# A change to a kernel

A Trainium2 kernel in Tile. Each change is traced through the code before it is run; then its result is given, and at the end why.

## The inputs

From the reference program:

~~~python
kernel_name = 'mk_seq_preln_d2_jaxref_r4_1acac3'
~~~

The reference program's inputs, by name, type and shape:

~~~text
L0_attn_x: float32 [4, 2048, 256]
L0_attn_ln1_w: float32 [256]
L0_attn_mu_r: float32 [256]
L0_attn_mu_k: float32 [256]
L0_attn_mu_v: float32 [256]
L0_attn_mu_w: float32 [256]
L0_attn_mu_g: float32 [256]
L0_attn_Wr: float32 [256, 256]
L0_attn_Wk: float32 [256, 256]
L0_attn_Wv: float32 [256, 256]
L0_attn_Wg: float32 [256, 256]
L0_attn_Wo: float32 [256, 256]
L0_attn_w0: float32 [256]
L0_attn_wA: float32 [256, 64]
L0_attn_wB: float32 [64, 256]
L0_attn_u: float32 [16, 16]
L0_attn_gn_w: float32 [16, 16]
L0_attn_gn_b: float32 [16, 16]
L0_attn_ln2_w: float32 [256]
L0_attn_ffn_w1: float32 [256, 1024]
L0_attn_ffn_w2: float32 [1024, 256]
L0_ffn_shared_up: float32 [2, 128, 256]
L0_ffn_shared_down: float32 [2, 256, 128]
L0_ffn_routed_up: float32 [16, 128, 256]
L0_ffn_routed_down: float32 [16, 256, 128]
L0_ffn_router_w: float32 [16, 256]
L1_attn_W_in: float32 [1024, 256]
L1_attn_W_conv: float32 [512, 1, 4]
L1_attn_b_conv: float32 [512]
L1_attn_W_x: float32 [32, 512]
L1_attn_W_dt: float32 [512, 512]
L1_attn_b_dt: float32 [512]
L1_attn_W_out: float32 [256, 512]
L1_attn_A_log: float32 [512, 16]
L1_attn_D: float32 [512]
L1_ffn_router_w0: float32 [256, 32]
L1_ffn_wg0: float32 [32, 256, 128]
L1_ffn_wu0: float32 [32, 256, 128]
L1_ffn_wd0: float32 [32, 128, 256]
L1_ffn_router_w1: float32 [256, 32]
L1_ffn_wg1: float32 [32, 256, 128]
L1_ffn_wu1: float32 [32, 256, 128]
L1_ffn_wd1: float32 [32, 128, 256]
~~~

## The kernel

This version passes the check below. Parts that the changes do not touch are left out, as marked.

~~~python
from contextlib import nullcontext
import numpy as np
import concourse.bacc as bacc
import concourse.bass as bass
import concourse.tile as tile
from concourse import mybir
from concourse._compat import with_exitstack
from concourse.bass_utils import run_bass_kernel_spmd
F32 = mybir.dt.float32
I32 = mybir.dt.int32
AF = mybir.ActivationFunctionType
ALU = mybir.AluOpType
AX = mybir.AxisListType
PSUM = bass.MemoryType.PSUM
DRAM = bass.MemoryType.DRAM
P = 128
D = 256
KC = D // P
TC = 512
S = TC // P
HD = 16
NFF = 1024
E0, K0, SH0 = 16, 4, 2
DI, NS, NCONV = 512, 16, 4
G = DI // P
E1, K1 = 32, 2
EPS_LN = 1e-5
EPS_RMS = 1e-6
C_ID, C_BLK, C_CEN, C_AVG, C_TRI, C_ONE = (i * P for i in range(6))
# ... lines 30 to 33 left out
QB = 32
NC = P // QB
# ... lines 36 to 38 left out
M_CONV, M_BC, M_BD, M_D, M_A = 0, 16, 20, 24, 28
# ... lines 40 to 45 left out
class Common:
    def __init__(self, tc, pool, consts):
# ... lines 48 to 50 left out
        self.eps = pool.tile([P, 3], F32, name="eps_sb")
        for i, v in enumerate((EPS_LN, EPS_RMS, 1.0)):
            self.nc.vector.memset(self.eps[:, i : i + 1], v)
        self.ident = self.c[:, C_ID : C_ID + P]
    def mat(self, col):
        return self.c[:, col : col + P]
    def stats(self, pool, xt):
        nc = self.nc
        st = pool.tile([P, S, 6], F32, name="bn_st")
        mv = pool.tile([P, S, 2], F32, name="bn_mv")
        for s in range(S):
            nc.vector.bn_stats(st[:, s, :], xt[:, s, :])
            nc.vector.bn_aggr(mv[:, s, :], st[:, s, :])
        return mv
    def rsqrt(self, pool, v, which, name):
        r = pool.tile([P, S], F32, name=name)
        self.nc.scalar.activation(r, v, AF.Sqrt, bias=self.eps[:, which : which + 1])
        self.nc.vector.reciprocal(r, r)
        return r
# ... lines 70 to 75 left out
    def to_features(self, psum, tok, put):
        for kc in range(KC):
            pt = psum.tile([P, TC], F32, tag="mm", name="pt")
            for s in range(S):
                self.nc.tensor.transpose(
                    pt[:, s * P : (s + 1) * P], tok[:, s, kc * P : (kc + 1) * P], self.ident
                )
            put(kc, pt)
@with_exitstack
def rwkv_phase(ctx, tc, cm, nb, nt, x_in, x_out, w):
    nc = tc.nc
    wp = ctx.enter_context(tc.tile_pool(name="a_w", bufs=1))
    p1 = ctx.enter_context(tc.tile_pool(name="a_1", bufs=1))
    p2 = ctx.enter_context(tc.tile_pool(name="a_2", bufs=2))
    sm = ctx.enter_context(tc.tile_pool(name="a_s", bufs=3))
    psum = ctx.enter_context(tc.tile_pool(name="a_ps", bufs=4, space=PSUM))
    pacc = ctx.enter_context(tc.tile_pool(name="a_acc", bufs=2, space=PSUM))
    dram = ctx.enter_context(tc.tile_pool(name="a_dr", bufs=3, space=DRAM))
# ... lines 94 to 112 left out
    state = wp.tile([P, nb, KC, HD], F32, name="a_state")
    nc.vector.memset(state, 0.0)
    def col(v, kc):
        return vec[:, v + kc : v + kc + 1]
    def project(name, xm, put):
        for mc in range(KC):
            pp = psum.tile([P, TC], F32, tag="mm", name=f"p_{name}")
            for kc in range(KC):
                nc.tensor.matmul(
                    pp, sq[name][:, kc, mc * P : (mc + 1) * P], xm[:, kc, :],
                    start=(kc == 0), stop=(kc == KC - 1),
                )
            put(mc, pp)
    def front(b, t):
        xt = p2.tile([P, S, D], F32, name="a_x")
        nc.sync.dma_start(xt, x_in(b, t).rearrange("(s p) d -> p s d", p=P))
        mv = cm.stats(sm, xt)
        rs = cm.rsqrt(sm, mv[:, :, 1], 0, "a_rs")
# ... lines 131 to 134 left out
        xn = p2.tile([P, S, D], F32, name="a_xn")
# ... lines 136 to 166 left out
        pl = psum.tile([P, TC], F32, tag="mm", name="p_lora")
        for kc in range(KC):
# ... lines 169 to 174 left out
            pw = psum.tile([P, TC], F32, tag="mm", name="p_w")
            nc.tensor.matmul(pw, wb[:, mc * P : (mc + 1) * P], tw, start=True, stop=True)
            nc.scalar.activation(d[:, mc, :], pw, AF.Exp, bias=col(V_W0, mc))
        nc.scalar.activation(d, d, AF.Exp, scale=-1.0)
        return xt, xn, r, k, v, d, g, vd
    JB, JS = 8, 4
    def back(b, t, xt, xn, r, k, v, d, g, vd):
        acc = pacc.tile([P, KC, TC], F32, tag="acc", name="a_acc")
        for half in range(KC):
# ... lines 184 to 215 left out
        for half in range(KC):
# ... lines 217 to 220 left out
            pb = psum.tile([P, TC], F32, tag="mm", name="p_bonus")
            nc.tensor.matmul(pb, cm.mat(C_BLK), ruk, start=True, stop=True)
            nc.vector.tensor_tensor(ruk, pb, v[:, half, :], ALU.mult)
            oh = o[:, half, :]
            nc.vector.tensor_tensor(oh, acc[:, half, :], ruk, ALU.add)
            pc = psum.tile([P, TC], F32, tag="mm", name="p_cen")
            nc.tensor.matmul(pc, cm.mat(C_CEN), oh, start=True, stop=True)
            s2 = p2.tile([P, TC], F32, name="a_s2")
            nc.scalar.activation(s2, pc, AF.Square)
            pv = psum.tile([P, TC], F32, tag="mm", name="p_var")
            nc.tensor.matmul(pv, cm.mat(C_AVG), s2, start=True, stop=True)
            nc.scalar.activation(s2, pv, AF.Sqrt, bias=cm.eps[:, 0:1])
            nc.vector.reciprocal(s2, s2)
            nc.vector.tensor_tensor(oh, pc, s2, ALU.mult)
            nc.vector.tensor_scalar(oh, oh, col(V_GNW, half), col(V_GNB, half), ALU.mult, ALU.add)
            nc.vector.tensor_tensor(oh, oh, g[:, half, :], ALU.mult)
        po = pacc.tile([P, S, D], F32, tag="acc", name="a_po")
        for s in range(S):
            for kc in range(KC):
                nc.tensor.matmul(
                    po[:, s, :], o[:, kc, s * P : (s + 1) * P], sq["Wo"][:, kc, :],
                    start=(kc == 0), stop=(kc == KC - 1),
                )
        x1 = p1.tile([P, S, D], F32, name="a_x1")
        nc.vector.tensor_tensor(x1, po, xn, ALU.add)
        mv = cm.stats(sm, x1)
        ms = sm.tile([P, S], F32, name="a_ms")
        nc.vector.tensor_tensor(ms, mv[:, :, 0], mv[:, :, 0], ALU.mult)
        nc.vector.tensor_tensor(ms, ms, mv[:, :, 1], ALU.add)
        rs = cm.rsqrt(sm, ms, 1, "a_rs")
        h2n = p1.tile([P, S, D], F32, name="a_h2n")
        for s in range(S):
            nc.vector.tensor_scalar_mul(h2n[:, s, :], x1[:, s, :], rs[:, s : s + 1])
        h2 = p1.tile([P, KC, TC], F32, name="a_h2")
        cm.to_features(
            psum, h2n,
            lambda kc, pt: nc.scalar.activation(h2[:, kc, :], pt, AF.Copy, scale=col(V_LN2, kc)),
        )
        nc.gpsimd.tensor_tensor(x1, x1, xt, ALU.add)
        a = p1.tile([P, NFF // P, TC], F32, name="a_act")
        for fc in range(NFF // P):
            pf = psum.tile([P, TC], F32, tag="mm", name="p_f1")
            for kc in range(KC):
                nc.tensor.matmul(
                    pf, w1[:, kc, fc * P : (fc + 1) * P], h2[:, kc, :],
                    start=(kc == 0), stop=(kc == KC - 1),
                )
            nc.scalar.activation(a[:, fc, :], pf, AF.Gelu)
        pf = pacc.tile([P, S, D], F32, tag="acc", name="a_pf")
# ... lines 270 to 275 left out
        nc.vector.tensor_tensor(x1, pf, x1, ALU.add)
        nc.sync.dma_start(x_out(b, t).rearrange("(s p) d -> p s d", p=P), x1)
    pipeline(nb, nt, front, back)
def pipeline(nb, nt, front, back):
    ahead = None
    for t in range(nt):
        for b in range(nb):
            got = front(b, t)
            if ahead is not None:
                back(*ahead)
            ahead = (b, t, *got)
    back(*ahead)
@with_exitstack
def moe_phase(ctx, tc, cm, nb, nt, x_in, x_out, w, beside=None):
    nc = tc.nc
    ne = SH0 + E0
    wp = ctx.enter_context(tc.tile_pool(name="b_w", bufs=1))
    p2 = ctx.enter_context(tc.tile_pool(name="b_2", bufs=2))
    p3 = ctx.enter_context(tc.tile_pool(name="b_3", bufs=3))
    sm = ctx.enter_context(tc.tile_pool(name="b_s", bufs=3))
    psum = ctx.enter_context(tc.tile_pool(name="b_ps", bufs=4, space=PSUM))
    pacc = ctx.enter_context(tc.tile_pool(name="b_acc", bufs=2, space=PSUM))
    dram = ctx.enter_context(tc.tile_pool(name="b_dr", bufs=3, space=DRAM))
    router = wp.tile([P, KC, E0], F32, name="b_router")
    nc.scalar.dma_start(router, w["router"].rearrange("(c p) e -> p c e", p=P))
    up = wp.tile([P, ne, KC, P], F32, name="b_up")
    nc.scalar.dma_start(up, w["up"].rearrange("e (c p) m -> p e c m", p=P))
    down = wp.tile([P, ne, D], F32, name="b_down")
    nc.scalar.dma_start(down, w["down"].rearrange("e p d -> p e d"))
    def front(b, t):
        if beside is not None:
            beside(b, t)
        xt = p2.tile([P, S, D], F32, name="b_x")
        nc.sync.dma_start(xt, x_in(b, t).rearrange("(s p) d -> p s d", p=P))
        mv = cm.stats(sm, xt)
        rs = cm.rsqrt(sm, mv[:, :, 1], 0, "b_rs")
        xn = p2.tile([P, S, D], F32, name="b_xn")
        cm.normalize(xn, xt, mv, rs)
        y = p2.tile([P, KC, TC], F32, name="b_y")
        cm.to_features(psum, xn, lambda kc, pt: nc.scalar.copy(y[:, kc, :], pt))
        pl = psum.tile([P, S, E0], F32, tag="mm", name="p_logit")
        for s in range(S):
            for kc in range(KC):
                nc.tensor.matmul(
                    pl[:, s, :], y[:, kc, s * P : (s + 1) * P], router[:, kc, :],
                    start=(kc == 0), stop=(kc == KC - 1),
                )
        prob = softmax(nc, sm, pl, S, E0, "b_prob")
        left = sm.tile([P, S, E0], F32, name="b_left")
        nc.vector.tensor_copy(left, prob)
        for _ in range(K0):
            _, hot = first_max(cm, sm, left, S, E0, "b_hot")
            nc.vector.scalar_tensor_tensor(left, hot, -4.0, left, ALU.mult, ALU.add)
        gate = sm.tile([P, S, E0], F32, name="b_gate")
        nc.vector.scalar_tensor_tensor(gate, left, -1.0, prob, ALU.is_lt, ALU.mult)
        pg = psum.tile([E0, TC], F32, tag="mm", name="p_gate")
        for s in range(S):
            nc.tensor.transpose(pg[:, s * P : (s + 1) * P], gate[:, s, :], cm.ident)
        gt = sm.tile([E0, TC], F32, name="b_gt")
        nc.scalar.copy(gt, pg)
        gd = dram.tile([E0, TC], F32, name="b_gd")
        nc.sync.dma_start(gd, gt)
        return xt, y, gd
    GB = 4
    def back(b, t, xt, y, gd):
        acc = pacc.tile([P, S, D], F32, tag="acc", name="b_acc")
        def down_proj(e, act):
            for s in range(S):
                nc.tensor.matmul(
                    acc[:, s, :], act[:, s * P : (s + 1) * P], down[:, e, :],
                    start=(e == 0 and s % 2 == 0), stop=(e == ne - 1), skip_group_check=True,
                )
        ahead = None
        for e in range(ne):
            r = e - SH0
            if r >= 0 and r % GB == 0:
                gb = p2.tile([P, GB, TC], F32, name="b_gb")
                nc.sync.dma_start(
                    gb.rearrange("p e t -> p (e t)"), bcast_dram(gd[r : r + GB, :], P)
                )
            pu = psum.tile([P, TC], F32, tag="mm", name="p_up")
            for kc in range(KC):
                nc.tensor.matmul(
                    pu, up[:, e, kc, :], y[:, kc, :], start=(kc == 0), stop=(kc == KC - 1)
                )
            act = p3.tile([P, TC], F32, name="b_act")
            nc.scalar.activation(act, pu, AF.Gelu)
            if r >= 0:
                nc.vector.tensor_tensor(act, act, gb[:, r % GB, :], ALU.mult)
            if ahead is not None:
                down_proj(*ahead)
            ahead = (e, act)
        down_proj(*ahead)
        xo = p2.tile([P, S, D], F32, name="b_xo")
        nc.vector.tensor_tensor(xo, acc, xt, ALU.add)
        nc.sync.dma_start(x_out(b, t).rearrange("(s p) d -> p s d", p=P), xo)
    pipeline(nb, nt, front, back)
def softmax(nc, pool, logits, n, ne, name):
    mx = pool.tile([P, n], F32, name=f"{name}_mx")
    nc.vector.tensor_reduce(mx, logits, AX.X, ALU.max)
    p = pool.tile([P, n, ne], F32, tag=name, name=name)
    nc.vector.tensor_tensor(p, logits, mx.unsqueeze(2).to_broadcast([P, n, ne]), ALU.subtract)
    nc.scalar.activation(p, p, AF.Exp)
    nc.vector.tensor_reduce(mx, p, AX.X, ALU.add)
    nc.vector.reciprocal(mx, mx)
    nc.vector.tensor_tensor(p, p, mx.unsqueeze(2).to_broadcast([P, n, ne]), ALU.mult)
    return p
def first_max(cm, pool, v, n, ne, name):
    nc = cm.nc
    hot = pool.tile([P, n, ne], F32, name=name)
    m = pool.tile([P, n], F32, name=f"{name}_m")
    i = pool.tile([P, n], F32, name=f"{name}_i")
    iota = cm.c[:, C_IOTA : C_IOTA + ne].unsqueeze(1).to_broadcast([P, n, ne])
    nc.vector.tensor_reduce(m, v, AX.X, ALU.max)
    nc.vector.tensor_tensor(hot, v, m.unsqueeze(2).to_broadcast([P, n, ne]), ALU.is_equal)
    nc.vector.scalar_tensor_tensor(hot, hot, -64.0, iota, ALU.mult, ALU.add)
    nc.vector.tensor_reduce(i, hot, AX.X, ALU.min)
    nc.vector.tensor_tensor(hot, hot, i.unsqueeze(2).to_broadcast([P, n, ne]), ALU.is_equal)
    return m, hot
@with_exitstack
def mamba_phase(ctx, tc, cm, nb, nt, x_in, x_out, xn_out, logits, w):
    nc = tc.nc
    wp = ctx.enter_context(tc.tile_pool(name="c_w", bufs=1))
# ... lines 399 to 404 stand in the diff
    pacc = ctx.enter_context(tc.tile_pool(name="c_acc", bufs=1, space=PSUM))
    dram = ctx.enter_context(tc.tile_pool(name="c_dr", bufs=3, space=DRAM))
    NM = NS // NC
    vec = wp.tile([P, M_END], F32, name="c_vec")
    nc.scalar.dma_start(vec, w["mvec"])
    red = wp.tile([P, QB], F32, name="c_red")
    nc.scalar.dma_start(red, w["consts"][:, C_RED:C_END])
    win = wp.tile([P, KC, 2 * DI], F32, name="c_win")
    nc.scalar.dma_start(win, w["W_in"].rearrange("(c p) n -> p c n", p=P))
    wx = wp.tile([P, G, NS], F32, name="c_wx")
    nc.scalar.dma_start(wx, w["W_x"].rearrange("(c p) n -> p c n", p=P))
    wdt = wp.tile([P, G, DI], F32, name="c_wdt")
    nc.scalar.dma_start(wdt, w["W_dt"].rearrange("(c p) n -> p c n", p=P))
    wout = wp.tile([P, G, D], F32, name="c_wout")
    nc.scalar.dma_start(wout, w["W_out"].rearrange("(c p) n -> p c n", p=P))
    router = wp.tile([P, KC, 2 * E1], F32, name="c_router")
    nc.scalar.dma_start(router, w["router1"].rearrange("(c p) n -> p c n", p=P))
    am = wp.tile([P, G * NS], F32, name="c_A")
    nc.scalar.activation(am, vec[:, M_A : M_A + G * NS], AF.Exp)
    nc.vector.tensor_scalar_mul(am, am, -1.0)
    one = wp.tile([P, 2], F32, name="c_one")
    nc.vector.memset(one[:, 0:1], 1.0)
    nc.vector.memset(one[:, 1:2], -1.0)
    ones = cm.mat(C_ONE)[0:1, 0:1].to_broadcast([1, TC])
    bdt = wp.tile([1, DI], F32, name="c_bdt")
    nc.scalar.dma_start(bdt, w["b_dt"])
    dd_w = wp.tile([P, G, P], F32, name="c_Dw")
    for g in range(G):
        nc.vector.tensor_scalar_mul(dd_w[:, g, :], cm.ident, vec[:, M_D + g : M_D + g + 1])
    past = wp.tile([P, nb, G, NCONV - 1], F32, name="c_past")
    nc.vector.memset(past, 0.0)
    state = wp.tile([P, nb, G, NM, NC], F32, name="c_state")
# ... lines 437 to 585 stand in the diff
def grouped_phase(ctx, tc, cm, nt, x_in, xn_in, logits, xs, x_out, w):
    nc = tc.nc
    nblk = blocks(nt)
    keep = ctx.enter_context(tc.tile_pool(name="d_k", bufs=1))
    wnp = ctx.enter_context(tc.tile_pool(name="d_wn", bufs=nt // S))
    dram = ctx.enter_context(tc.tile_pool(name="d_dr", bufs=1, space=DRAM))
    wn = []
    for q in range(nt // S):
        wn.append(wnp.tile([P, S, D], F32, name="d_wn"))
        nc.scalar.dma_start(wn[q], xn_in(q).rearrange("(s p) d -> p s d", p=P))
    pos = [keep.tile([P, 2 * nt], I32, name=f"d_pos{k}") for k in range(K1)]
    wgt = [keep.tile([P, 2 * nt], F32, name=f"d_wgt{k}") for k in range(K1)]
    owner = keep.tile([1, 2, nblk], I32, name="d_owner")
    route(tc, cm, nt, nblk, logits, pos, wgt, owner)
    for g in range(2):
        for i in range(nt):
            for k in range(K1):
                put = nc.gpsimd.indirect_dma_start(
                    out=xs[g][:],
                    out_offset=bass.IndirectOffsetOnAxis(
                        ap=pos[k][:, g * nt + i : g * nt + i + 1], axis=0
                    ),
                    in_=wn[i // S][:, i % S, :],
                    in_offset=None,
                )
                if i + k > 0:
                    tc.declare_no_dep(put.ins, group=f"put{g}", reason="rows are distinct")
                tc.add_to_no_dep_group(f"put{g}", put.ins)
    accp = ctx.enter_context(tc.tile_pool(name="d_a", bufs=1))
    acc = accp.tile([P, nt, D], F32, name="d_acc")
    for q in range(nt // S):
        nc.scalar.dma_start(
            acc[:, q * S : (q + 1) * S, :], x_in(q).rearrange("(s p) d -> p s d", p=P)
        )
    p2 = ctx.enter_context(tc.tile_pool(name="d_2", bufs=2))
    p3 = ctx.enter_context(tc.tile_pool(name="d_3", bufs=3))
    wp = ctx.enter_context(tc.tile_pool(name="d_w", bufs=2 * S))
    yp = ctx.enter_context(tc.tile_pool(name="d_y", bufs=8))
    psum = ctx.enter_context(tc.tile_pool(name="d_ps", bufs=4, space=PSUM))
    pacc = ctx.enter_context(tc.tile_pool(name="d_acc", bufs=2, space=PSUM))
    ys = [dram.tile([nblk * P, D], F32, name=f"d_ys{g}") for g in range(2)]
    loads = []
    def hidden(g, q):
        xb = p3.tile([P, S, D], F32, name="d_xb")
        nc.sync.dma_start(
            xb, xs[g][q * S * P : (q + 1) * S * P, :].rearrange("(s p) d -> p s d", p=P)
        )
        ws = []
        for j in range(S):
            i = q * S + j
            ws.append(wp.tile([P, 6 * P], F32, name="d_wb"))
            with tc.issue_after(loads[-1].ins) if loads else nullcontext():
                e = nc.sync.value_load(owner[0:1, g, i : i + 1], min_val=0, max_val=E1 - 1)
            loads.append(
                nc.sync.dma_start(
                    ws[j], w[f"experts{g}"][bass.ds(e, 1), :, :].rearrange("o p n -> p (o n)")
                )
            )
        xt = p2.tile([P, KC, TC], F32, name="d_xt")
        cm.to_features(psum, xb, lambda kc, pt: nc.vector.tensor_copy(xt[:, kc, :], pt))
        pg, pu = (psum.tile([P, TC], F32, tag="mm", name=f"p_{n}") for n in ("gate", "up"))
        for j in range(S):
            cols = slice(j * P, (j + 1) * P)
            for m, pp in enumerate((pg, pu)):
                for kc in range(KC):
                    c = (m * KC + kc) * P
                    nc.tensor.matmul(
                        pp[:, cols], ws[j][:, c : c + P], xt[:, kc, cols],
                        start=(kc == 0), stop=(kc == KC - 1),
                    )
        h = p2.tile([P, TC], F32, name="d_h")
        nc.scalar.activation(h, pg, AF.Silu)
        nc.vector.tensor_tensor(h, h, pu, ALU.mult)
        return h, ws
    def finish(g, q, h, ws):
        po = pacc.tile([P, S, D], F32, name="p_down")
        for j in range(S):
            nc.tensor.matmul(
                po[:, j, :], h[:, j * P : (j + 1) * P], ws[j][:, 4 * P : 6 * P],
                start=True, stop=True,
            )
        yb = p2.tile([P, S, D], F32, name="d_yb")
        nc.scalar.copy(yb, po)
# ... lines 669 to 671 left out
    def combine(g, i):
        for k in range(K1):
            c = g * nt + i
            y = yp.tile([P, D], F32, name="d_y")
            nc.gpsimd.indirect_dma_start(
# ... lines 677 to 679 left out
                in_offset=bass.IndirectOffsetOnAxis(ap=pos[k][:, c : c + 1], axis=0),
            )
            nc.vector.scalar_tensor_tensor(
                acc[:, i, :], y, wgt[k][:, c : c + 1], acc[:, i, :], ALU.mult, ALU.add
# ... lines 684 to 697 left out
    for i in range(nt):
        combine(1, i)
        if i % S == S - 1:
            q = i // S
            nc.sync.dma_start(
                x_out(q).rearrange("(s p) d -> p s d", p=P), acc[:, q * S : (q + 1) * S, :]
            )
@with_exitstack
def route(ctx, tc, cm, nt, nblk, logits, pos, wgt, owner):
    nc = tc.nc
    n = 2 * nt
    pool = ctx.enter_context(tc.tile_pool(name="r_1", bufs=1))
    psum = ctx.enter_context(tc.tile_pool(name="r_ps", bufs=4, space=PSUM))
    lg = pool.tile([P, 2, nt, E1], F32, tag="r_a", name="r_lg")
    for g in range(2):
        nc.sync.dma_start(lg[:, g, :, :], logits[:, :, g * E1 : (g + 1) * E1])
    prob = softmax(nc, pool, lg.rearrange("p g i e -> p (g i) e"), n, E1, "r_prob")
    hots = []
    for k in range(K1):
        top, hot = first_max(cm, pool, prob, n, E1, f"r_hot{k}")
        hots.append(hot)
        nc.vector.tensor_scalar_mul(wgt[k], top, 0.5)
        if k + 1 < K1:
            nc.vector.scalar_tensor_tensor(prob, hot, -4.0, prob, ALU.mult, ALU.add)
    both = pool.tile([P, n, E1], F32, tag="r_b", name="r_both")
    nc.vector.tensor_tensor(both, hots[0], hots[1], ALU.add)
    row = pool.tile([P, n, E1], F32, tag="r_a", name="r_row")
    tot = pool.tile([P, 2 * E1, nt], F32, tag="r_prob", name="r_tot")
    m = min(TC // E1, nt)
    for c in range(0, n, m):
        pr = psum.tile([P, m, E1], F32, name="p_rank")
        src = both[:, c : c + m, :].rearrange("p i e -> p (i e)")
        nc.tensor.matmul(
            pr.rearrange("p i e -> p (i e)"), cm.mat(C_TRI), src, start=True, stop=True
        )
        nc.scalar.copy(row[:, c : c + m, :], pr)
        pt = psum.tile([P, m, E1], F32, name="p_tot")
        nc.tensor.matmul(
            pt.rearrange("p i e -> p (i e)"), cm.mat(C_ONE), src, start=True, stop=True
        )
        g, i = c // nt, c % nt
        nc.scalar.copy(
            tot[:, g * E1 : (g + 1) * E1, i : i + m].rearrange("p e i -> p i e"), pt
        )
    go = pool.tile([P, 2 * E1, nt], F32, name="r_go")
    nc.vector.memset(go, 1.0)
    nc.vector.memset(go[:, :, 0:1], 0.0)
    upto = pool.tile([P, 2 * E1, nt], F32, name="r_upto")
    nc.vector.tensor_tensor_scan(
        upto.rearrange("p e i -> p (e i)"), go.rearrange("p e i -> p (e i)"),
        tot.rearrange("p e i -> p (e i)"), 0.0, ALU.mult, ALU.add,
# ... lines 749 to 751 left out
    nc.vector.tensor_tensor(
        go, upto[:, :, nt - 1 : nt].to_broadcast([P, 2 * E1, nt]),
        first.unsqueeze(1).to_broadcast([P, 2 * E1, nt]), ALU.is_gt,
    )
    nb = pool.tile([P, 2 * E1], F32, name="r_nb")
    nc.vector.tensor_reduce(nb, go, AX.X, ALU.add)
    ends = pool.tile([P, 2 * E1], F32, name="r_ends")
    for g in range(2):
        e = slice(g * E1, (g + 1) * E1)
        nc.vector.tensor_tensor_scan(
            ends[:, e], cm.mat(C_ONE)[:, :E1], nb[:, e], 0.0, ALU.mult, ALU.add
# ... lines 763 to 770 left out
    for g in range(2):
        rows = row[:, g * nt : (g + 1) * nt, :]
# ... lines 773 to 790 left out
def layers(tc, nb, nt, w, out):
# ... lines 792 to 795 left out
    rows = blocks(tiles) * P
    with (
        tc.tile_pool(name="const", bufs=1) as pool,
        tc.tile_pool(name="between", bufs=1, space=DRAM) as dram,
    ):
        cm = Common(tc, pool, w["consts"])
# ... lines 802 to 806 left out
        x1, x2, x3, xn = (chunks(name) for name in ("x1", "x2", "x3", "xn"))
        logits = dram.tile([P, tiles, 2 * E1], F32, name="logits_dr")
        xs = [dram.tile([rows, D], F32, name=f"xs{g}_dr") for g in range(2)]
# ... lines 810 to 879 left out
def kernel(**inputs):
# ... lines 881 to 884 left out
    args = {
# ... lines 886 to 895 left out
~~~

## The check

Each version is built for the chip and then run in the instruction-level simulator with its race detector on. The run must end, and the outputs must be finite and agree with the reference within bounds. A version can fail by a data race, a semaphore race, a deadlock, NaN or inf, wrong values, a read of memory that it has not written, or a refusal by the build. The simulator fills memory that was never written with NaN and refuses most reads of bytes that still belong to an earlier tile. Tile gives a tile its slot at its first write; tiles of one tag take their slots in the order in which the code first writes them, while other ready work may be reordered; a deadlock over slots is found when the kernel is built.

## Change 1, to the kernel above

~~~diff
--- before.py
+++ after.py
@@ -399,6 +399,7 @@
     p1 = ctx.enter_context(tc.tile_pool(name="c_1", bufs=1))
     p2 = ctx.enter_context(tc.tile_pool(name="c_2", bufs=2))
     p3 = ctx.enter_context(tc.tile_pool(name="c_3", bufs=3))
+    p4 = ctx.enter_context(tc.tile_pool(name="c_4", bufs=4))
     sm = ctx.enter_context(tc.tile_pool(name="c_s", bufs=3))
     psum = ctx.enter_context(tc.tile_pool(name="c_ps", bufs=3, space=PSUM))
     pda = ctx.enter_context(tc.tile_pool(name="c_pda", bufs=4, space=PSUM))
@@ -437,149 +438,321 @@
     nc.vector.memset(state, 0.0)
     def col(v, i):
         return vec[:, v + i : v + i + 1]
-    def normalized(xt, name):
-        mv = cm.stats(sm, xt)
-        rs = cm.rsqrt(sm, mv[:, :, 1], 0, "c_rs")
-        sh = sm.tile([P, S], F32, name="c_sh")
+    def rows(ap):
+        return ap.rearrange("(s p) d -> p s d", p=P)
+    def moments(mv, name):
+        rs = sm.tile([P, S], F32, name=f"{name}_rs")
+        nc.scalar.activation(rs, mv[:, :, 1], AF.Ln, bias=cm.eps[:, 0:1])
+        nc.scalar.activation(rs, rs, AF.Exp, scale=-0.5)
+        return rs
+    def shift(mv, rs, name):
+        sh = sm.tile([P, S], F32, name=f"{name}_sh")
         nc.vector.scalar_tensor_tensor(sh, mv[:, :, 0], -1.0, rs, ALU.mult, ALU.mult)
-        out = p1.tile([P, S, D], F32, tag="c_n", name=name)
-        for s in range(S):
-            nc.scalar.activation(
-                out[:, s, :], xt[:, s, :], AF.Identity, bias=sh[:, s : s + 1],
-                scale=rs[:, s : s + 1],
-            )
+        return sh
+    def normal(out, x, s, rs, sh):
+        nc.scalar.activation(
+            out[:, s, :], x[:, s, :], AF.Identity, bias=sh[:, s : s + 1], scale=rs[:, s : s + 1]
+        )
+    def transposes(x, kc):
+        pt = psum.tile([P, TC], F32, tag="mm", name="pt")
+        for s in range(S):
+            nc.tensor.transpose(
+                pt[:, s * P : (s + 1) * P], x[:, s, kc * P : (kc + 1) * P], cm.ident
+            )
+        return pt
+    def copies(name, src, n, over):
+        out = p2.tile([P, n, TC], F32, name=name)
+        ap = bass.AP(
+            src.tensor, src.offset, [[over[0] * TC, NC], [over[1] * TC, QB], [1, n * TC]]
+        )
+        nc.sync.dma_start(out.rearrange("p n t -> p (n t)"), ap)
         return out
-    def front(b, t):
-        xt = p2.tile([P, S, D], F32, name="c_x")
-        nc.sync.dma_start(xt, x_in(b, t).rearrange("(s p) d -> p s d", p=P))
-        xn = normalized(xt, "c_xn")
-        z = p1.tile([P, KC, TC], F32, name="c_z")
-        cm.to_features(psum, xn, lambda kc, pt: nc.scalar.copy(z[:, kc, :], pt))
-        def project(n):
+    STEPS = G * NS
+    AHEAD = STEPS + 16
+    H = NCONV - 1
+    plan = {}
+    def at(step, fn, *args):
+        plan.setdefault(step, []).append((fn, args))
+    def front(n, c):
+        b, t = n % nb, n // nb
+        f = n * STEPS - AHEAD
+        def load():
+            c["x"] = p3.tile([P, S, D], F32, name="c_x")
+            nc.sync.dma_start(c["x"], rows(x_in(b, t)))
+            c["st"] = sm.tile([P, S, 6], F32, name="bn_st")
+            c["mv"] = sm.tile([P, S, 2], F32, name="bn_mv")
+        def stats(s):
+            nc.vector.bn_stats(c["st"][:, s, :], c["x"][:, s, :])
+            nc.vector.bn_aggr(c["mv"][:, s, :], c["st"][:, s, :])
+        def scale():
+            c["rs"] = moments(c["mv"], "c")
+        def move():
+            c["sh"] = shift(c["mv"], c["rs"], "c")
+            c["xn"] = p1.tile([P, S, D], F32, tag="c_n", name="c_xn")
+        def turn(kc):
+            c["pt"] = transposes(c["xn"], kc)
+        def turned(kc):
+            if kc == 0:
+                c["z"] = p1.tile([P, KC, TC], F32, tag="c_z", name="c_z")
+            nc.scalar.copy(c["z"][:, kc, :], c["pt"])
+        def project(i):
             pp = psum.tile([P, TC], F32, tag="mm", name="p_in")
             for kc in range(KC):
                 nc.tensor.matmul(
-                    pp, win[:, kc, n * P : (n + 1) * P], z[:, kc, :],
+                    pp, win[:, kc, i * P : (i + 1) * P], c["z"][:, kc, :],
                     start=(kc == 0), stop=(kc == KC - 1),
                 )
-            return pp
-        H = NCONV - 1
-        xs = p2.tile([P, G, TC], F32, name="c_xs")
-        for g in range(G):
+            c["pp"] = pp
+        def taken(g):
             xc = p2.tile([P, TC + H], F32, name="c_xc")
             nc.scalar.copy(xc[:, 0:H], past[:, b, g, :])
-            pp = project(g)
-            nc.scalar.copy(xc[:, H : TC + H], pp)
+            nc.scalar.copy(xc[:, H : TC + H], c["pp"])
+            cv = psum.tile([P, TC], F32, tag="mm", name="p_cv")
+            nc.scalar.activation(cv, c["pp"], AF.Copy, scale=col(M_CONV, g * NCONV + H))
             nc.scalar.copy(past[:, b, g, :], xc[:, TC : TC + H])
-            cv = psum.tile([P, TC], F32, tag="mm", name="p_cv")
-            nc.scalar.activation(cv, pp, AF.Copy, scale=col(M_CONV, g * NCONV + H))
+            c["xc"], c["cv"] = xc, cv
+        def conv(g, i):
+            if g == i == 0:
+                c["xs"] = p2.tile([P, G, TC], F32, name="c_xs")
+            out = c["xs"][:, g, :] if i == H - 1 else c["cv"]
+            nc.vector.scalar_tensor_tensor(
+                out, c["xc"][:, i : TC + i], col(M_CONV, g * NCONV + i), c["cv"],
+                ALU.mult, ALU.add,
+            )
+        def silu_x():
+            for g in range(G):
+                nc.scalar.activation(
+                    c["xs"][:, g, :], c["xs"][:, g, :], AF.Silu, bias=col(M_BC, g)
+                )
+            nc.scalar.preload_act_table_set("natural_log_exp_and_others")
+        def taken_res(g):
+            if g == 0:
+                c["res"] = p2.tile([P, G, TC], F32, name="c_res")
+            nc.scalar.copy(c["res"][:, g, :], c["pp"])
+        def silu_res():
+            for g in range(G):
+                nc.scalar.activation(c["res"][:, g, :], c["res"][:, g, :], AF.Silu)
+            nc.scalar.preload_act_table_set("natural_log_exp_and_others")
+        def b_of():
+            pb = psum.tile([NS, TC], F32, tag="mm", name="p_B")
+            for g in range(G):
+                nc.tensor.matmul(
+                    pb, wx[:, g, :], c["xs"][:, g, :], start=(g == 0), stop=(g == G - 1)
+                )
+            c["pb"] = pb
+        def b_out():
+            bt = p1.tile([NS, TC], F32, name="c_bt")
+            nc.scalar.copy(bt, c["pb"])
+            c["bd"] = dram.tile([NS, TC], F32, name="c_bd")
+            nc.scalar.dma_start(c["bd"], bt)
+        def b_in():
+            c["bb"] = copies("c_bb", c["bd"][:, :], NM, (NM, 0))
+        def dt_of(g, half):
+            if half == 0:
+                c["pd", g] = psum.tile([P, TC], F32, tag="mm", name="p_dt")
+            for k in range(2 * half, 2 * half + 2):
+                nc.tensor.matmul(
+                    c["pd", g], wdt[:, k, g * P : (g + 1) * P], c["xs"][:, k, :],
+                    start=(k == 0), stop=False,
+                )
+            if half == 1:
+                nc.tensor.matmul(
+                    c["pd", g], bdt[:, g * P : (g + 1) * P], ones, start=False, stop=True
+                )
+        def soft(g, i):
+            if i == 0:
+                c["e", g] = p2.tile([P, TC], F32, name="c_e")
+                nc.scalar.activation(c["e", g], c["pd", g], AF.Abs)
+            elif i == 1:
+                nc.scalar.activation(c["e", g], c["e", g], AF.Exp, scale=-1.0)
+            elif i == 2:
+                c["up"] = p1.tile([P, TC], F32, name="c_up")
+                nc.scalar.activation(c["up"], c["e", g], AF.Identity, bias=one[:, 0:1])
+            elif i == 3:
+                c["ln"] = p1.tile([P, TC], F32, name="c_ln")
+                nc.scalar.activation(c["ln"], c["up"], AF.Ln)
+            else:
+                nc.scalar.activation(c["up"], c["up"], AF.Identity, bias=one[:, 1:2])
+        def logs(g):
+            nc.gpsimd.tensor_tensor(c["e", g], c["e", g], c["up"], ALU.subtract)
+            nc.gpsimd.tensor_tensor(c["e", g], c["e", g], c["ln"], ALU.add)
+        def dt(g):
+            c["dt", g] = p2.tile([P, TC], F32, name="c_dt")
+            nc.vector.scalar_tensor_tensor(
+                c["dt", g], c["pd", g], 0.0, c["e", g], ALU.max, ALU.add
+            )
+        def dx(g):
+            c["dx", g] = p2.tile([P, TC], F32, name="c_dx")
+            nc.gpsimd.tensor_tensor(c["dx", g], c["dt", g], c["xs"][:, g, :], ALU.mult)
+        def put(g, k):
+            if g == k == 0:
+                c["sd"] = dram.tile([G, 2, QB, NC, TC], F32, name="c_sd")
+            nc.scalar.dma_start(
+                c["sd"][g, k].rearrange("i q t -> q i t"), c[("dt", "dx")[k], g]
+            )
+        at(f - 12, load)
+        for s in range(S):
+            at(f + s, stats, s)
+        at(f + 5, scale)
+        at(f + 6, move)
+        for s in range(S):
+            at(f + 8 + s // 2, lambda s=s: normal(c["xn"], c["x"], s, c["rs"], c["sh"]))
+        for kc in range(KC):
+            at(f + 11 + 3 * kc, turn, kc)
+            at(f + 13 + 3 * kc, turned, kc)
+        for g in range(G):
+            k = f + 18 + 3 * g
+            at(k, project, g)
+            at(k + 2, taken, g)
             for i in range(H):
-                nc.vector.scalar_tensor_tensor(
-                    cv, xc[:, i : TC + i], col(M_CONV, g * NCONV + i), cv, ALU.mult, ALU.add
-                )
-            nc.scalar.activation(xs[:, g, :], cv, AF.Silu, bias=col(M_BC, g))
-        res = p2.tile([P, G, TC], F32, name="c_res")
+                at(k + 3 + i, conv, g, i)
+        at(f + 34, silu_x)
         for g in range(G):
-            nc.scalar.activation(res[:, g, :], project(G + g), AF.Silu)
-        pb = psum.tile([NS, TC], F32, tag="mm", name="p_B")
+            at(f + 30 + 3 * g, project, G + g)
+            at(f + 32 + 3 * g, taken_res, g)
+        at(f + 46, silu_res)
+        at(f + 42, b_of)
+        at(f + 46, b_out)
+        at(f + 54, b_in)
         for g in range(G):
-            nc.tensor.matmul(pb, wx[:, g, :], xs[:, g, :], start=(g == 0), stop=(g == G - 1))
-        bt = p1.tile([NS, TC], F32, name="c_bt")
-        nc.scalar.copy(bt, pb)
-        bd = dram.tile([NS, TC], F32, name="c_bd")
-        nc.scalar.dma_start(bd, bt)
-        sd = dram.tile([G, 2, QB, NC, TC], F32, name="c_sd")
-        for g in range(G):
-            pd = psum.tile([P, TC], F32, tag="mm", name="p_dt")
-            for c in range(G):
-                nc.tensor.matmul(
-                    pd, wdt[:, c, g * P : (g + 1) * P], xs[:, c, :],
-                    start=(c == 0), stop=False,
-                )
+            k = f + 44 + 6 * g
+            at(k, dt_of, g, 0)
+            at(k + 2, dt_of, g, 1)
+            for i in range(5):
+                at(k + 6 + i, soft, g, i)
+            at(k + 11, logs, g)
+            at(k + 14, dt, g)
+            at(k + 15, dx, g)
+            at(k + 16, put, g, 0)
+            at(k + 19, put, g, 1)
+    def back(n, c):
+        b, t = n % nb, n // nb
+        f = n * STEPS
+        def steps_in(g):
+            c["dtr", g] = copies("c_dtr", c["sd"][g, 0], NC, (0, NC))
+        def inputs_in(g):
+            c["dxr", g] = copies("c_dxr", c["sd"][g, 1], NC, (0, NC))
+        def enter(g, m):
+            c["u", g, m] = p4.tile([P, NC, TC], F32, name="c_u")
+            nc.gpsimd.tensor_tensor(
+                c["u", g, m], c["dxr", g],
+                c["bb"][:, m : m + 1, :].to_broadcast([P, NC, TC]), ALU.mult,
+            )
+        def decay(i):
+            g, q = i // NS, i % NC
+            c["da", i] = pda.tile([P, TC], F32, name="c_da")
+            nc.scalar.activation(
+                c["da", i], c["dtr", g][:, q, :], AF.Exp, scale=am[:, i : i + 1]
+            )
+        def scan(i):
+            g, m, q = i // NS, i % NS // NC, i % NC
+            u = c["u", g, m][:, q, :]
+            nc.vector.tensor_tensor_scan(
+                u, c["da", i], u, state[:, b, g, m, q : q + 1], ALU.mult, ALU.add
+            )
+        def keep(g, m):
+            nc.scalar.copy(state[:, b, g, m, :], c["u", g, m][:, :, TC - 1])
+        def begin(g):
+            c["acc"] = pacc.tile([P, TC], F32, name="p_y")
             nc.tensor.matmul(
-                pd, bdt[:, g * P : (g + 1) * P], ones, start=False, stop=True
-            )
-            dt = p2.tile([P, TC], F32, name="c_dt")
-            e = p2.tile([P, TC], F32, name="c_e")
-            nc.scalar.activation(e, pd, AF.Abs)
-            nc.scalar.activation(e, e, AF.Exp, scale=-1.0)
-            up = p1.tile([P, TC], F32, name="c_up")
-            nc.scalar.activation(up, e, AF.Identity, bias=one[:, 0:1])
-            ln = p1.tile([P, TC], F32, name="c_ln")
-            nc.scalar.activation(ln, up, AF.Ln)
-            nc.scalar.activation(up, up, AF.Identity, bias=one[:, 1:2])
-            nc.gpsimd.tensor_tensor(e, e, up, ALU.subtract)
-            nc.gpsimd.tensor_tensor(e, e, ln, ALU.add)
-            nc.vector.scalar_tensor_tensor(dt, pd, 0.0, e, ALU.max, ALU.add)
-            dx = p2.tile([P, TC], F32, name="c_dx")
-            nc.gpsimd.tensor_tensor(dx, dt, xs[:, g, :], ALU.mult)
-            nc.scalar.dma_start(sd[g, 0].rearrange("i q t -> q i t"), dt)
-            nc.scalar.dma_start(sd[g, 1].rearrange("i q t -> q i t"), dx)
-        return xt, xs, res, bd, sd
-    def copies(pool, name, src, n, over):
-        out = pool.tile([P, n, TC], F32, name=name)
-        ap = bass.AP(
-            src.tensor, src.offset, [[over[0] * TC, NC], [over[1] * TC, QB], [1, n * TC]]
-        )
-        nc.sync.dma_start(out.rearrange("p n t -> p (n t)"), ap)
-        return out
-    def back(b, t, xt, xs, res, bd, sd):
-        bb = copies(p2, "c_bb", bd[:, :], NM, (NM, 0))
-        y = p1.tile([P, G, TC], F32, name="c_y")
-        for g in range(G):
-            dtr = copies(p3, "c_dtr", sd[g, 0], NC, (0, NC))
-            dxr = copies(p3, "c_dxr", sd[g, 1], NC, (0, NC))
-            acc = pacc.tile([P, TC], F32, name="p_y")
-            nc.tensor.matmul(
-                acc, dd_w[:, g, :], xs[:, g, :], start=True, stop=False, skip_group_check=True
-            )
-            for m in range(NM):
-                u = p3.tile([P, NC, TC], F32, name="c_u")
-                nc.gpsimd.tensor_tensor(
-                    u, dxr, bb[:, m : m + 1, :].to_broadcast([P, NC, TC]), ALU.mult
-                )
-                for q in range(NC):
-                    i = (g * NM + m) * NC + q
-                    da = pda.tile([P, TC], F32, name="c_da")
-                    nc.scalar.activation(da, dtr[:, q, :], AF.Exp, scale=am[:, i : i + 1])
-                    nc.vector.tensor_tensor_scan(
-                        u[:, q, :], da, u[:, q, :], state[:, b, g, m, q : q + 1],
-                        ALU.mult, ALU.add,
-                    )
-                nc.scalar.copy(state[:, b, g, m, :], u[:, :, TC - 1])
-                for q in range(NC):
+                c["acc"], dd_w[:, g, :], c["xs"][:, g, :], start=True, stop=False,
+                skip_group_check=True,
+            )
+        def add(g, m):
+            for q in range(NC):
+                nc.tensor.matmul(
+                    c["acc"][q * QB : (q + 1) * QB, :], red, c["u", g, m][:, q, :],
+                    start=False, stop=(m == NM - 1), skip_group_check=True,
+                )
+        def gated(g):
+            if g == 0:
+                c["y"] = p1.tile([P, G, TC], F32, name="c_y")
+            nc.vector.tensor_tensor(c["y"][:, g, :], c["acc"], c["res"][:, g, :], ALU.mult)
+        def out_of(h):
+            if h == 0:
+                c["xo"] = p1.tile([P, S, D], F32, name="c_xo")
+            c["po", h] = psum.tile([P, 2, D], F32, tag="mm", name="p_out")
+            for s in range(2):
+                for g in range(G):
+                    k = (2 * h + s) * P
                     nc.tensor.matmul(
-                        acc[q * QB : (q + 1) * QB, :], red, u[:, q, :],
-                        start=False, stop=(m == NM - 1), skip_group_check=True,
-                    )
-            nc.vector.tensor_tensor(y[:, g, :], acc, res[:, g, :], ALU.mult)
-        xo = p1.tile([P, S, D], F32, name="c_xo")
-        for h in range(0, S, 2):
-            po = psum.tile([P, 2, D], F32, tag="mm", name="p_out")
-            for s in range(h, h + 2):
-                for g in range(G):
-                    nc.tensor.matmul(
-                        po[:, s - h, :], y[:, g, s * P : (s + 1) * P], wout[:, g, :],
+                        c["po", h][:, s, :], c["y"][:, g, k : k + P], wout[:, g, :],
                         start=(g == 0), stop=(g == G - 1),
                     )
-            nc.vector.tensor_tensor(xo[:, h : h + 2, :], po, xt[:, h : h + 2, :], ALU.add)
-        nc.sync.dma_start(x_out(b, t).rearrange("(s p) d -> p s d", p=P), xo)
-        wn = normalized(xo, "c_wn")
-        nc.scalar.dma_start(xn_out(b, t).rearrange("(s p) d -> p s d", p=P), wn)
-        wt = p1.tile([P, KC, TC], F32, tag="c_z", name="c_wt")
-        cm.to_features(psum, wn, lambda kc, pt: nc.scalar.copy(wt[:, kc, :], pt))
-        pl = psum.tile([P, S, 2 * E1], F32, tag="mm", name="p_logit")
-        for s in range(S):
-            for kc in range(KC):
-                nc.tensor.matmul(
-                    pl[:, s, :], wt[:, kc, s * P : (s + 1) * P], router[:, kc, :],
-                    start=(kc == 0), stop=(kc == KC - 1),
-                )
-        lg = sm.tile([P, S, 2 * E1], F32, name="c_lg")
-        nc.scalar.copy(lg, pl)
-        i = (b * nt + t) * S
-        nc.scalar.dma_start(logits[:, i : i + S, :], lg)
-    pipeline(nb, nt, front, back)
+        def summed(h):
+            r = slice(2 * h, 2 * h + 2)
+            nc.vector.tensor_tensor(c["xo"][:, r, :], c["po", h], c["x"][:, r, :], ALU.add)
+        def store():
+            nc.sync.dma_start(rows(x_out(b, t)), c["xo"])
+            c["st"] = sm.tile([P, S, 6], F32, name="bn_st")
+            c["mv"] = sm.tile([P, S, 2], F32, name="bn_mv")
+        def stats(s):
+            nc.vector.bn_stats(c["st"][:, s, :], c["xo"][:, s, :])
+            nc.vector.bn_aggr(c["mv"][:, s, :], c["st"][:, s, :])
+        def scale():
+            c["rs"] = moments(c["mv"], "c")
+        def move():
+            c["sh"] = shift(c["mv"], c["rs"], "c")
+            c["wn"] = p1.tile([P, S, D], F32, tag="c_n", name="c_wn")
+        def store_wn():
+            nc.scalar.dma_start(rows(xn_out(b, t)), c["wn"])
+        def turn(kc):
+            c["pt"] = transposes(c["wn"], kc)
+        def turned(kc):
+            if kc == 0:
+                c["wt"] = p1.tile([P, KC, TC], F32, tag="c_z", name="c_wt")
+            nc.scalar.copy(c["wt"][:, kc, :], c["pt"])
+        def logit():
+            c["pl"] = psum.tile([P, S, 2 * E1], F32, tag="mm", name="p_logit")
+            for s in range(S):
+                for kc in range(KC):
+                    nc.tensor.matmul(
+                        c["pl"][:, s, :], c["wt"][:, kc, s * P : (s + 1) * P], router[:, kc, :],
+                        start=(kc == 0), stop=(kc == KC - 1),
+                    )
+        def logit_out():
+            lg = sm.tile([P, S, 2 * E1], F32, name="c_lg")
+            nc.scalar.copy(lg, c["pl"])
+            i = (b * nt + t) * S
+            nc.scalar.dma_start(logits[:, i : i + S, :], lg)
+        for g in range(G):
+            k = f + NS * g
+            at(k - 20, inputs_in, g)
+            at(k - 16, steps_in, g)
+            at(k + 4, begin, g)
+            for m in range(NM):
+                at(k + NC * m - 8, enter, g, m)
+                at(k + NC * m + 5, keep, g, m)
+                at(k + NC * m + 5, add, g, m)
+            at(k + NS + 3, gated, g)
+        for i in range(STEPS):
+            at(f + i - 3, decay, i)
+            at(f + i, scan, i)
+        e = f + STEPS
+        for h in range(2):
+            at(e + 4 + 4 * h, out_of, h)
+            at(e + 8 + 4 * h, summed, h)
+        at(e + 13, store)
+        for s in range(S):
+            at(e + 13 + s, stats, s)
+        at(e + 18, scale)
+        at(e + 20, move)
+        for s in range(S):
+            at(e + 21 + s // 2, lambda s=s: normal(c["wn"], c["xo"], s, c["rs"], c["sh"]))
+        at(e + 23, store_wn)
+        for kc in range(KC):
+            at(e + 24 + 3 * kc, turn, kc)
+            at(e + 26 + 3 * kc, turned, kc)
+        at(e + 30, logit)
+        at(e + 34, logit_out)
+    for n in range(nb * nt):
+        c = {}
+        front(n, c)
+        back(n, c)
+    with tc.manual_schedule():
+        for step in sorted(plan):
+            for fn, args in plan[step]:
+                fn(*args)
 def blocks(nt):
     return K1 * nt + E1
 @with_exitstack
~~~

### Trace

1. The hunks in order.
 - Pools: `p4` (`c_4`, bufs=4) joins; `c_x` moves to `p3`, `c_u` to `p4`, and `c_dtr`/`c_dxr` to `p2`.
 - Helpers: `normalized` is split into `moments` (now Ln and Exp instead of Sqrt and reciprocal), `shift` and `normal`; `transposes` replaces `to_features`; `copies` always uses `p2`.
 - `plan`/`at`: every action gets a step number; `STEPS = 64`, `AHEAD = 80`.
 - `front`: among others the tags `c_x`, `c_n`, `c_z`, `mm`, `c_xs`, `c_res`, `c_bt`, `c_e`, `c_up`, `c_ln`, `c_dt`, `c_dx`, and the DRAM tiles `c_bd` and `c_sd`.
 - `back`: among others `c_dtr`, `c_dxr`, `c_u`, `c_da`, `p_y`, `c_y`, `c_xo`, `c_n`, `c_z`, `mm`, `c_lg`.
 - The tail: `with tc.manual_schedule()` runs the plan in sorted step order instead of `pipeline`. Within one step the order is that of insertion, so chunk n's `front` comes before its `back`, and earlier chunks come first.

2. Space. A [P, 4, 512] fp32 tile is 8 KiB per partition. Before, `c_dtr`, `c_dxr` and `c_u` held 3 slots each, 72 KiB, and `c_x` held 2×4 KiB, in all 80 KiB. Now it is 16 + 16 + 32 + 12 = 76 KiB. The changed tiles shrink. PSUM is still 3 + 4 + 1 = 8 banks, and each tile used there is at most 2 KiB.

3. Can the three `mm` slots run out in the fixed order? Let r be the step relative to a front's `f`. The back two chunks earlier falls at r=20–24 (`p_out` 0), 24–28 (`p_out` 1), 40–42 and 43–45 (`pt`), and 46–50 (`p_logit`).
 - r=20: `p_in` 0, `p_out` 0, then `cv` 0: three.
 - r=23: `conv(0, 2)` was inserted before `taken(1)`, so `cv` 0 is read out first; `p_out` 0, `p_in` 1, `cv` 1: three.
 - r=24: `summed(0)` precedes `out_of(1)`, then `project(2)`: three.
 - r=44: `p_B`, `pt`, `p_dt` 0; r=46: `p_B`, `p_dt` 0, `p_logit`; r=50: `logit_out` precedes the new `p_dt` 1.
 - r=56: `p_dt` 0 (until 58), 1, 2; r=62: `p_dt` 1 (until 64), 2, 3.
 - r=75, the next front's `pt`, meets only `p_dt` 3 (until 76).
The count never needs a fourth slot.

4. The other rings, with F = 64n.
 - `c_da`: `scan(j)` is inserted before `decay(j + 3)`, so at most three stay ahead in four slots.
 - `c_u`: entered at 16g+4m-8 and last read at 16g+4m+5; the fourth-earlier tile ended three steps before each entry.
 - `c_n`: `c_xn` occupies phase 56–62 of 64 and `c_wn` phase 21–27. `c_z`: phase 61 to 23 for `c_z`, 26–30 for `c_wt`.
 - `p_y`: `gated(g)` at 16g+19 and the next `begin` at 16g+20.
 - `c_x`: loaded at F-92 and last read at F+76; its slot's next load is at F+100.
 - `c_dtr`: loaded at 16g-16, last read at 16g+12, slot reused at 16g+16.
No ring cycle appears.

5. The dictionary. Does a name get overwritten before its reader runs? `c["pp"]` is written at `k` and read at `k+2`, with the next write at `k+3`. `c["cv"]` is replaced by `taken(g+1)` at `k+5`, after `conv(g, 2)` in that same step. Back's `c["mv"]`, `c["rs"]` and `c["sh"]` are made past F+76, after the front's readers. Each `n` has a new `c` passed as an argument, and the lambdas bind `s=s`.

6. The DRAM round trip for B. `b_out` at f+46 writes `c["bd"]` and `b_in` at f+54 reads it; `enter(0, 0)` at F-8 follows `b_in` at F-26. Writer before reader.

7. The DRAM round trip for dt and dx. Writers: `k = f + 44 + 6 * g`, that is F-36+6g, then `at(k + 16, put, g, 0)` and `at(k + 19, put, g, 1)`. So `sd[g, 0]` is written at F-20+6g and `sd[g, 1]` at F-17+6g. Readers: in `back`, `k = f + NS * g`, then `at(k - 20, inputs_in, g)` and `at(k - 16, steps_in, g)`, at F-20+16g and F-16+16g.
 - `steps_in`, reading `sd[g, 0]`: g=0 written -20, read -16; g=1 -14 against 0; g=3 -2 against 32. Ordered.
 - `inputs_in`, reading `c["sd"][g, 1]`: g=1 written -11, read -4; g=2 -5 against 12; g=3 1 against 28. Ordered.
 - `inputs_in` for g=0: the read is at step F-20, but `put(0, 1)` is at step F-17. The read comes three steps before its writer.

8. Does a same-step order rescue it? At F-20 `put(0, 0)` precedes `inputs_in(0)`, since `front(n, c)` is called first. So `c["sd"]` exists, but that write covers only `c["sd"][0, 0]`. The [0, 1] half is a separate range, reached through `src.offset`. `dx(0)` at F-21 has filled `c_dx` in SBUF only.

9. Does tracked dependency rescue it? Tile's edges follow traced accesses: a read traced before the write becomes write-after-read, so `put(0, 1)` waits for the copy instead of feeding it. `for step in sorted(plan)` issues in that order for n=0: step -20 reads, step -17 writes. No other line writes `sd[0, 1]` of this tile.

10. What is read: chunk 0 copies 32×4×512 floats from bytes this tile never wrote. They are unwritten memory or, if the DRAM space was used by an earlier pool, still an earlier tile's bytes. If let through, the bytes go through `c_dxr` and `enter(0, m)` into the scan and its state, so NaN would follow as a consequence.

11. Remaining places. The Pool operations (`logs`, `dx`, `enter`) use only SBUF tiles, respecting the rule in the Trainium skill's PSUM page that GpSimd cannot touch PSUM. `c_e` lives from k+6 to k+14 with spacing 6 in two slots; `c_up` is freed at k+11 before its next write at k+14. The Trainium skill does not say how `preload_act_table_set` is checked; nothing printed shows a fault there.

12. Weighing. Slot cycles and bank use close by the counts above. The read in `inputs_in(0)` before `put(0, 1)` is certain on every schedule and already met in the first chunk. The forecast is a read of bytes their tile has not yet written; a report as NaN on the way is the nearest alternative.

Verdict before the run: it reads memory that it has not written, or goes out of bounds (chance of passing: 4 in 100).

### Result

The version produced NaN or inf.

~~~text
NonfiniteError: c_sd_11568 has 262144 nan elements, 100%
~~~

## Trying a fix

Step 7 found it: `inputs_in(0)` at F-20 precedes `put(0, 1)` at F-17. `c_sd_11568` is that `c_sd` tile; 262144 is the `c_dxr` copy's 128×4×512 elements, 100% unwritten. Reading at `k - 16` supplies the order; `steps_in` stays.

~~~diff
--- before.py
+++ after.py
@@ -718,5 +718,5 @@
         for g in range(G):
             k = f + NS * g
-            at(k - 20, inputs_in, g)
+            at(k - 16, inputs_in, g)
             at(k - 16, steps_in, g)
             at(k + 4, begin, g)
~~~

For g=0 the copy now stands at F-16, after `put(0, 1)` at F-17; later groups keep wider margins. `enter(0, 0)` at F-8 still follows. In the two-slot `c_dxr` ring the tile being replaced is last read at 16g-28, before the new load at 16g-16. No tile is added and space is unchanged. Recounted PSUM and SBUF rings close; the remaining risk is a second fault hidden by the early stop. Chance of passing: 90 in 100.

The patched version passed the check.

The pass confirms that reading from F-16 on, after F-17, cures the fault; it was not run on a chip. The margin is one step for g=0, and the `c_dxr` copy gives up four steps of lead. No further place needs mending.

## Why change 1 failed

Rule, from the code and the check: a float read of a DRAM tile issued before its writer, of bytes that nothing has written yet, gets the NaN fill. The old kernel was protected because `front` issued both writes before `back` issued the reads. A chip would be harmed too, since the scan would take bytes of no defined content (not run).

The trace in hindsight. Step 7 decided it: "The read comes three steps before its writer." Steps 8 and 9 removed the possible rescues. The recount confirms these steps and the slot counts of steps 3 and 4. Step 10's "32×4×512 floats" is the distinct data, 65536, which the copy broadcasts fourfold. The result settles step 10's either-or for the read reported: never-written memory, met as NaN at `c_sd` itself, earlier than the scan. Step 12 expected the report as an unwritten read and kept NaN as the nearest alternative. The patched version passed with step 11's `preload_act_table_set` calls in place, so no second fault showed in the check.

To carry over. When a loop is recast as a hand-numbered step plan, compute for each tile that one action writes and another reads, DRAM round trips included, the write and read steps of every index, the first one on its own: later indices can be ordered with ease while index 0 reads ahead of its write, and a write to one half of a tile covers nothing of the other.
